# A change to a kernel

A Trainium2 kernel in raw Bass. Each change is traced through the code before it is run; then its result is given, and at the end why.

## The inputs

From the reference program:

~~~python
kernel_name = 'mk_gnn_preln_d4_gnn_r16_4f8170'
~~~

The reference program's inputs, by name, type and shape:

~~~text
x: float32 [625, 512]
src: int32 [20000]
dst: int32 [20000]
edge_attr_4: float32 [20000, 4]
edge_attr_64: float32 [20000, 64]
edge_attr_8: float32 [20000, 8]
edge_type_8: int32 [20000]
edge_weight: float32 [20000]
L0_gnn_W: float32 [512, 1024]
L0_gnn_b: float32 [512]
L1_gnn_basis0: float32 [4, 512, 512]
L1_gnn_comp0: float32 [8, 4]
L1_gnn_bias0: float32 [512]
L1_gnn_loop0: float32 [512, 512]
L1_gnn_basis1: float32 [4, 512, 512]
L1_gnn_comp1: float32 [8, 4]
L1_gnn_bias1: float32 [512]
L1_gnn_loop1: float32 [512, 512]
L2_gnn_W_up0: float32 [128, 128]
L2_gnn_W_up1: float32 [128, 128]
L2_gnn_W_mlp1: float32 [8, 64]
L2_gnn_W_mlp2: float32 [64, 64]
L2_gnn_W_mlp3: float32 [64, 64]
L2_gnn_W_mlp4: float32 [64, 512]
L2_gnn_W_out0: float32 [256, 128]
L2_gnn_W_out1: float32 [256, 128]
L3_gnn_W1: float32 [1088, 512]
L3_gnn_b1: float32 [512]
L3_gnn_W2: float32 [512, 512]
L3_gnn_b2: float32 [512]
L3_gnn_W3: float32 [1024, 512]
L3_gnn_b3: float32 [512]
L3_gnn_W4: float32 [512, 512]
L3_gnn_b4: float32 [512]
L3_gnn_gamma: float32 [512]
L3_gnn_beta: float32 [512]
~~~

## The kernel

This version passes the check below. Parts that the changes do not touch are left out, as marked.

~~~python
import numpy as np
import concourse.bass as bass
from concourse import mybir
from contextlib import ExitStack
FP32 = mybir.dt.float32
BF16 = mybir.dt.bfloat16
FP16 = mybir.dt.float16
I32 = mybir.dt.int32
U32 = mybir.dt.uint32
ALU = mybir.AluOpType
ACT = mybir.ActivationFunctionType
AX = mybir.AxisListType
P = 128
NODES, D, EDGES = 625, 512, 20000
NB, BN = 5, 125
# ... lines 16 to 18 left out
SG = TG * P
TH = TG // 2
HG = TH * P
RING = 4
NH = (EDGES + NB * (HG - 1)) // HG
NG = -(-NH // 2)
NH = 2 * NG
NT = NG * TG
RECORD = 80
A64, A8, SMALL, SRC, DST = 0, 64, 72, 77, 78
Y, WEIGHT = 0, 4
RELS, BASES = 8, 4
MUL, HID = 128, 64
CELL = 16
BUCKETS = NB * (P // CELL)
# ... lines 34 to 40 left out
BESIDE = (58, 72)
BATCH = 8
PW = NB * P
COEFS = 2 * BASES
# ... lines 45 to 51 stand in the diff
class Program:
    def __init__(self, nc, args, out):
        self.nc, self.inp, self.out = nc, args, out
        self.keep = ExitStack()
    def sb(self, name, shape, dt=FP32, ctx=None):
        return (ctx or self.keep).enter_context(self.nc.sbuf_tensor(name, shape, dt))
def constants(pg):
    nc = pg.nc
    pg.iota_free = pg.sb("iota_free", [P, P])
    pg.iota_src = pg.sb("iota_src", [P, PW], FP16)
    pg.iota_lane = pg.sb("iota_lane", [P, PT], BF16)
    pg.iota16 = pg.sb("iota16", [P, P], BF16)
    pg.lane_no = pg.sb("lane_no", [P, 1])
    pg.ident = pg.sb("ident", [P, P])
    pg.ones = pg.sb("ones", [P, P])
    pg.ident16 = pg.sb("ident16", [P, P], BF16)
    pg.before = pg.sb("before", [P, P])
    pg.ones16 = pg.sb("ones16", [P, 1], BF16)
    pg.ln2 = pg.sb("ln2", [P, 1])
    pg.log_bias = pg.sb("log_bias", [P, 1])
    pg.share_bias = pg.sb("share_bias", [P, 1])
    pg.record = pg.sb("slot_record", [P, NT, 4])
    pg.src_row = pg.sb("src_row", [P, NT], U32)
    pg.dst_in_block = pg.sb("dst_in_block", [P, NT])
    pg.block_of_tile = pg.sb("block_of_tile", [P, NT])
    pg.block_of_half = pg.sb("block_of_half", [1, NH], I32)
    pg.slot_row = pg.sb("slot_row", [EP, EC], U32)
    pg.x = pg.sb("x", [BN, NB, D])
    pg.x_stats = pg.sb("x_stats", [BN, NB, 6])
    pg.h_room = pg.sb("h", [P, NB, D])
    pg.h = pg.h_room[0:BN, :, :]
    pg.hT = pg.sb("hT", [P, D // P, NODES])
    pg.iota_twice = pg.hT[:, :, :].rearrange("p f n -> p (f n)")[:, PT:2 * PT].bitcast(BF16)\
        .rearrange("p (t j) -> p t j", j=2)
    pg.sorted = nc.dram_tensor("sorted_records", [NT * P, RECORD], FP32).ap()
    pg.pair_keep, pg.pair_once = ExitStack(), ExitStack()
    pg.pairs = pg.sb("pairs", [P, NB, COEFS + 1, PW], ctx=pg.pair_keep)
    pg.edge_record = pg.sb("edge_record", [P, LANDED, RECORD], ctx=pg.pair_keep)
    pg.last_ends = pg.sb("last_ends", [EP, EARLY - FIRST, 2], ctx=pg.pair_keep)
    pg.pair_src = pg.sb("pair_src", [P, PT], ctx=pg.pair_once)
    pg.pair_cell = pg.sb("pair_cell", [P, PT, CELL], BF16, pg.pair_once)
    pg.pair_high = pg.sb("pair_high", [P, PT, COEFS + 1], BF16, pg.pair_once)
    pg.pair_rest = pg.sb("pair_rest", [P, PT, COEFS], FP16, pg.pair_once)
    pg.pair_lane = pg.sb("pair_lane", [EP, EC], BF16, pg.pair_once)
    pg.pair_tile = pg.sb("pair_tile", [EP, EC], BF16, pg.pair_once)
    pg.key_part = pg.sb("key_part", [EP, 2, EC], FP16, pg.pair_once)
    pg.weight_part = pg.sb("weight_part", [EP, 3, EC], ctx=pg.pair_once)
    pg.weight_16 = pg.sb("edge_weight_16", [EP, 2, EC], BF16, pg.pair_once)
    pg.late_ends = pg.sb("late_ends", [EP, FIRST, 2], ctx=pg.pair_once)
    pg.column_of_item = pg.sb("column_of_item", [1, NI], I32, pg.pair_once)
    room = pg.pairs[:, :, :, :].rearrange("p s n d -> p (s n d)")
    late, rank, empty = (EC - EARLY) * RECORD, EC * BUCKETS, NT * RECORD // 5
    pg.late_record = room[0:EP, 0:late].rearrange("p (j r) -> p j r", r=RECORD)
    pg.bucket_rank = room[0:EP, late:late + rank].rearrange("p (b j) -> p b j", j=EC)
    pg.blank = room[:, late + rank:late + rank + empty]
    halves = room[0:EP, late + rank + empty:late + rank + empty + rank].bitcast(BF16)
    pg.first_in_row = halves[:, 0:rank].rearrange("p (b j) -> p b j", j=EC)
    pg.bucket_mine = halves[:, rank:2 * rank].rearrange("p (b j) -> p b j", j=EC)
    used = late + rank + empty + rank
    pg.bucket_slot = room[0:EP, used:used + rank].rearrange("p (b j) -> p b j", b=BUCKETS)
    pg.emptied = pg.keep.enter_context(nc.semaphore("emptied"))
    pg.x_in = pg.keep.enter_context(nc.semaphore("x_in"))
    pg.record_in = pg.keep.enter_context(nc.semaphore("late_record_in"))
    pg.scattered = pg.keep.enter_context(nc.semaphore("record_scattered"))
    pg.late_scattered = pg.keep.enter_context(nc.semaphore("late_record_scattered"))
    pg.arrived = [pg.keep.enter_context(nc.semaphore(f"arrived{b}")) for b in range(RING * TG)]
    pg.landed = [0] * (RING * TG)
    with nc.semaphore("filled") as filled, nc.Block() as block:
        @block.gpsimd
        def _(pool):
# ... lines 122 to 125 left out
            nc.gpsimd.iota(pg.iota_src[:, :], [[BN, NB], [1, P]], base=0, channel_multiplier=0,
                           allow_small_or_imprecise_dtypes=True)
            nc.gpsimd.iota(pg.iota16[:, :], [[1, P]], base=0, channel_multiplier=0,
                           allow_small_or_imprecise_dtypes=True)
            nc.gpsimd.iota(pg.lane_no[:, :], [[1, 1]], base=0, channel_multiplier=1,
                           allow_small_or_imprecise_dtypes=True)
            nc.gpsimd.memset(pg.ln2[:, :], float(np.log(2.0)))
            nc.gpsimd.memset(pg.log_bias[:, :], LOG_BIAS)
            nc.gpsimd.memset(pg.share_bias[:, :], SHARE_BIAS)
            nc.gpsimd.memset(pg.ones16[:, :], 1.0)
            nc.gpsimd.memset(pg.ident[:, :], 0.0).then_inc(filled, 1)
            nc.gpsimd.memset(pg.ones[:, :], 1.0).then_inc(filled, 1)
            pool.wait_ge(filled, 2)
# ... lines 139 to 142 left out
            nc.gpsimd.affine_select(out=pg.before[:, :], in_=pg.ones[:, :], compare_op=ALU.is_gt, fill=0.0,
                                    base=0, pattern=[[1, P]], channel_multiplier=-1)
def place_edges(pg):
    nc = pg.nc
    with ExitStack() as ctx:
# ... lines 148 to 158 left out
        total = pg.sb("total", [P, BUCKETS], ctx=ctx)
# ... lines 160 to 207 left out
        def _(pool):
# ... lines 209 to 226 left out
            for n in range(2):
                pool.wait_ge(sem["weight_part"], n + 1)
                rest = weight if n == 0 else pg.weight_part[:, 2, :]
# ... lines 230 to 271 left out
            def link(ins):
                done[0] += 1
                ins.then_inc(sem["chain"], 1)
                dve.wait_ge(sem["chain"], done[0])
# ... lines 276 to 374 left out
def order_pairs(pg):
    nc = pg.nc
    names_ps = pg.pair_once.enter_context(nc.psum_tensor("pair_names_ps", [P, 512], FP32))
    pg.names = names_ps[:, :].bitcast(BF16)[:, 0:PW]
    x_mv = pg.sb("x_mv", [BN, NB, 2], ctx=pg.pair_once)
    x_sd = pg.sb("x_sd", [BN, NB], ctx=pg.pair_once)
    pg.x_rs = pg.sb("x_rs", [BN, NB], ctx=pg.pair_once)
    pg.x_nmr = pg.sb("x_nmr", [BN, NB], ctx=pg.pair_once)
    with ExitStack() as ctx:
# ... lines 384 to 406 left out
        pg.minus_src = room_T[:, PT * COEFS:PT * (COEFS + 1)]
# ... lines 408 to 413 left out
        RELS_IN_ORDER = (6, 7, 0, 1, 2, 3, 4, 5)
# ... lines 415 to 417 left out
        lanes_hot, keys_hot, weights_hot, rests_hot, free, zeroed, placed, comp_in, chain = (
            ctx.enter_context(nc.semaphore(n)) for n in (
                "pair_lanes_hot", "pair_keys_hot", "pair_weights_hot", "pair_rests_hot", "pair_hot_free", "pair_zeroed", "pair_placed",
                "pair_comp_in", "pair_chain"))
# ... lines 422 to 428 left out
        x_chain, x_var, x_root = (ctx.enter_context(nc.semaphore(f"x_{n}")) for n in ("chain", "var", "root"))
# ... lines 430 to 521 left out
            def link(ins):
                done[0] += 1
                ins.then_inc(chain, 1)
                dve.wait_ge(chain, done[0])
# ... lines 526 to 634 left out
        last = pg.nc.scalar.copy(pg.edge_record[0:EP, begin:begin + ends.shape[1], column], ends[:, :, n])
# ... lines 636 to 643 left out
        rest = pg.sb("cell_rest", [P, 2, 2, COEFS, CELL], FP16, ctx)
        ps = [ctx.enter_context(nc.psum_tensor(f"pairs_ps{h}", [P, 6, 256], FP32)) for h in range(2)]
        names = pg.names
        first_hot, off_made, second_hot, cells_made, used, added = (
            ctx.enter_context(nc.semaphore(f"pairs_{n}"))
            for n in ("first_hot", "off_made", "second_hot", "cells_made", "used", "added"))
# ... lines 650 to 740 left out
def gather_sems(pg, ctx, tag, ring=2):
# ... lines 742 to 744 left out
    sems["before"] = list(pg.landed)
# ... lines 746 to 748 left out
def normalize(pg, tag, columns=None, sp_work=None, pool_work=None, pe_work=None, halves=False, room=None, stats=None):
# ... lines 750 to 754 left out
        mv = pg.sb(f"{tag}_mv", [BN, NB, 2], ctx=ctx)
        sd = pg.sb(f"{tag}_sd", [BN, NB], ctx=ctx)
        rs = pg.sb(f"{tag}_rs", [BN, NB], ctx=ctx)
        nmr = pg.sb(f"{tag}_nmr", [BN, NB], ctx=ctx)
        ps = [ctx.enter_context(nc.psum_tensor(f"{tag}_ps{i}", [P, D // P, P], FP32)) for i in range(2)]
        chain, var, root, scaled, normed, turned, high_made, taken = (
            ctx.enter_context(nc.semaphore(f"{tag}_{n}"))
            for n in ("chain", "var", "root", "scaled", "normed", "turned", "high_made", "taken"))
# ... lines 763 to 834 left out
def accumulate(nc, out, pairs):
    for n, (lhsT, rhs) in enumerate(pairs):
        last = nc.tensor.matmul(out, lhsT, rhs, start=(n == 0), stop=(n == len(pairs) - 1))
    return last
def nodes_of(b):
    return slice(b * BN, (b + 1) * BN)
# ... lines 841 to 843 left out
UT = 2 * TG
class ConvLoad:
    def __init__(self, pg, ctx):
        self.full = pg.sb("conv_w", [P, 4, D], ctx=ctx)
        self.w_in, self.w_split = (ctx.enter_context(pg.nc.semaphore(f"conv_{n}")) for n in ("w_in", "w_split"))
# ... lines 849 to 855 left out
        self.bias = pg.sb("conv_bias", [BN, CONVS, D], ctx=ctx)
# ... lines 857 to 887 left out
        bias = pg.sb("bias0", [BN, D], ctx=ctx)
        total = pg.sb("total0", [BN, D], ctx=ctx)
        totalT = pg.sb("total0T", [P, 2, 4, BN], BF16, ctx)
        count = pg.sb("count0", [BN, NB], ctx=ctx)
        share = pg.sb("share0", [BN, NB], ctx=ctx)
        count_ps = ctx.enter_context(nc.psum_tensor("count_ps", [P, D], FP32))
        bias_in, counted, made, scaled, turned, high, low, out_made, added, biased, split, chain = (
            ctx.enter_context(nc.semaphore(f"first_{n}")) for n in (
                "bias_in", "counted", "made", "scaled", "turned", "high", "low", "out_made", "added", "biased",
                "split", "chain"))
# ... lines 898 to 906 left out
        turn_ps = [ctx.enter_context(nc.psum_tensor(f"mean_turn{n}", [P, 4, P], FP32)) for n in range(2)]
        out_ps = [ctx.enter_context(nc.psum_tensor(f"first_out{n}", [P, D], FP32)) for n in range(2)]
# ... lines 909 to 1010 left out
            def link(ins):
                done[0] += 1
                ins.then_inc(chain, 1)
                dve.wait_ge(chain, done[0])
# ... lines 1015 to 1058 left out
def relation_conv(pg, c, room, stats):
# ... lines 1060 to 1062 left out
    CU = LANDED // (2 * UT)
# ... lines 1064 to 1161 left out
            def turn(u):
                pe.wait_ge(low_made, u + 1)
                if u >= 1:
                    pe.wait_ge(turned_taken, u)
                for t in range(UT):
                    last = nc.tensor.transpose(halves_ps[:, t * P:(t + 1) * P],
                                               parts[:, t, :, :].rearrange("p n a -> p (n a)"), pg.ident16[:, :])
                last.then_inc(turned_made, 1)
# ... lines 1170 to 1217 left out
            def take(u):
                act.wait_ge(turned_made, u + 1)
                if u >= 1:
                    act.wait_ge(stored, 16 * u)
                nc.scalar.copy(turned[:, :], halves_ps[:, :]).then_inc(turned_taken, 1)
# ... lines 1223 to 1253 left out
            def link(ins):
                done[0] += 1
                ins.then_inc(chain, 1)
                dve.wait_ge(chain, done[0])
# ... lines 1258 to 1334 left out
def message_pass(pg, tag, tableU, total, room, later):
# ... lines 1336 to 1339 left out
    with ExitStack() as ctx:
# ... lines 1341 to 1358 left out
        factor_ps = ctx.enter_context(nc.psum_tensor("u_factor_ps", [P, 512], FP32))
# ... lines 1360 to 1369 left out
        def upper(x):
            return x.bitcast(BF16)[..., 1::2]
# ... lines 1372 to 1450 left out
            def scatter(g, h, k):
                t = g * TG + k
                if k % TH == 0 and g >= 1:
                    pe.wait_ge(summed, 2 * (g - 1) + k // TH + 1)
                if k == 0:
                    pe.wait_ge(hot_ready, g + 1)
                pe.wait_ge(msg_dve, t + 1 + TG)
                pe.wait_ge(msg_act, t + 1)
                nc.tensor.matmul(sum_ps[k // TH][0:BN, 0:D], hot[:, g % HOTS * TG + k, :], msg[:, k, 0:D],
                                 start=(k % TH == 0), stop=(k % TH == TH - 1))
                nc.tensor.matmul(sum_ps[k // TH][0:BN, D:M], hot[:, g % HOTS * TG + k, :], msg[:, k, D:M],
                                 start=(k % TH == 0), stop=(k % TH == TH - 1)).then_inc(scattered, 1)
# ... lines 1463 to 1479 left out
        def _(act):
# ... lines 1481 to 1485 left out
            def vector_paths(g, h, k):
                t = g * TG + k
                act.wait_ge(t12_ready, t + 1)
                for m, at in enumerate((0, 2, 3, 4)):
                    of = slice(MUL, 2 * MUL) if m else slice(0, MUL)
                    last = nc.scalar.activation(msg[:, k, at * MUL:(at + 1) * MUL], t12[:, k % 2, of], ACT.Copy,
                                                scale=pg.record[:, bass.ds(t, 1), Y + m])
# ... lines 1493 to 1513 left out
        def _(dve):
# ... lines 1515 to 1527 left out
            def turn(g, r, k):
                for b in (r * TG + k, r * TG + k + 1):
                    dve.wait_ge(sems["arrived"][b], sems["before"][b] + g // RING * 16 + 16)
                nc.vector.tensor_tensor(
                    turned[:, k:k + 2, :, :],
                    got[:, r * TG + k:r * TG + k + 2, MUL:D].rearrange("p k (m u) -> p k m u", m=3),
                    factors[:, g * TG + k:g * TG + k + 2, :].rearrange("p k (m a) -> p k m a", a=1)
                    .broadcast_to([P, 2, 3, MUL]), ALU.mult).then_inc(turned_made, 1)
# ... lines 1536 to 1573 left out
            dve.sem_inc(sems["gather_free"], RING * TG)
            dve.sem_inc(msg_dve, TG)
            dve.sem_inc(scattered, 2 * TG)
# ... lines 1577 to 1579 left out
            nc.vector.tensor_tensor(w4_parts[:, :, 1, :], w4[:, :, :], w4_parts[:, :, 0, :],
                                    ALU.subtract).then_inc(parts_made, 1)
            dve.wait_ge(held, 1)
            hot_group(0)
            hid3_low_part(0, 0)
            for k in (0, 2):
# ... lines 1586 to 1592 stand in the diff
    bias2 = later.bias2
    got, sems, attr_in = gathers.got, gathers.sems, gathers.attr_in
    attrT, dst_all = gathers.attrT, gathers.dst_all
    with ExitStack() as ctx:
        hot = pg.sb("e_hot", [P, 2 * TG, P], BF16, ctx)
        hotT = pg.sb("e_hotT", [BN, 2, SG], BF16, ctx)
        off_lane = pg.sb("e_off_lane", [BN, 2, SG], BF16, ctx)
        offs_made = ctx.enter_context(nc.semaphore("e_offs_made"))
        first = pg.sb("e_first", [P, 2, 4, SG], ctx=ctx)
        first_low = pg.sb("e_first_low", [P, 2, 4, SG], BF16, ctx)
        msg_low = pg.sb("e_msg_low", [P, 2, 2, D], BF16, ctx)
# ... lines 1604 to 1610 stand in the diff
         mish1_ready, low1, two_ready, two_biased, grown2, widened2, logged2, den2_ready, mish2_ready,
         low2, added) = (
            ctx.enter_context(nc.semaphore(f"e_{n}")) for n in (
                "hot_ready", "scattered", "hotT_ready", "pre_ready", "grown1", "widened1",
                "logged1", "den1_ready", "mish1_ready", "low1", "two_ready", "two_biased", "grown2",
                "widened2", "logged2", "den2_ready", "mish2_ready", "low2", "added"))
        block = ctx.enter_context(nc.Block())
        def upper(x):
            return x.bitcast(BF16)[..., 1::2]
        def steps(eng, body):
            def group(g, r, at):
                for u in range(2):
                    body(2 * g + u, g, r, u, at)
            group_by_group(eng, group)
        def ahead_of(at):
            return at + 2 < NG
        @block.sync
        def _(sp):
            def attributes(g, h):
                sp.wait_ge(pre_ready, 2 * g - 2 + 2 * RING)
                gathers.attributes(pg, sp, g, h)
# ... lines 1632 to 1634 left out
            for i in range(len(loads)):
# ... lines 1636 to 1638 left out
                for to, src in loads[i]:
                    sp.dma_start(to, src).then_inc(later.tail_in, 16)
            with sp.Fori(len(loads), NG // 2) as i:
# ... lines 1642 to 1644 left out
        def _(pool):
            def low_of_first(n, r, u):
                pool.wait_ge(mish1_ready, n + 1 + 2)
                full = first[:, r % 2, 2 * u:2 * u + 2, :]
# ... lines 1649 to 1654 stand in the diff
            def body(n, g, r, u, at):
                if at + 2 < NG or (at + 2 == NG and u == 0):
                    low_of_first(n + AHEAD - 1, r + 1 + u, 1 - u)
                if at + RING < NG:
                    if u == 0:
                        pool.wait_ge(pre_ready, 2 * (g + RING) + 2)
                        gathers.rows(pg, pool, g + RING, r)
                    gathers.gather(pg, table_src, r, 2 * u)
                    gathers.gather(pg, table_src, r, 2 * u + 1)
                low_of_second(n, u)
            for g in range(2, RING):
                gathers.rows(pg, pool, g, g)
# ... lines 1667 to 1672 left out
        def _(pe):
            def first_layer(n, g, r, u):
                h = r % 2
                blocks = [nc.tensor.value_load(pg.block_of_half[0:1, bass.ds(2 * g + half, 1)], min_val=0,
# ... lines 1677 to 1684 left out
                for i in range(2):
                    f = 2 * u + i
                    cols = slice(f * P, (f + 1) * P)
                    ps = pre_ps[u][:, i, :]
# ... lines 1689 to 1696 left out
                    for k in range(TG):
                        for part in range(2):
                            last = nc.tensor.matmul(pre_ps[u][:, i, k * P:(k + 1) * P],
# ... lines 1700 to 1702 left out
            def second_layer(n, g, r, u, i):
# ... lines 1704 to 1706 left out
                tile = slice(k * P, (k + 1) * P)
                pairs = []
                for f in range(4):
                    high, low = upper(first[:, r % 2, f, tile]), first_low[:, r % 2, f, tile]
                    pairs += [(high, w2[:, 0, f, :]), (high, w2[:, 1, f, :]), (low, w2[:, 0, f, :])]
                accumulate(nc, two_ps[:, i, :], pairs).then_inc(two_ready, 1)
            def scatter(n, g, r, u):
                pe.wait_ge(low2, n + 1 + 2)
                pe.wait_ge(hot_ready, g + 1)
                pe.wait_ge(added, n + 1)
                for i in range(2):
                    for part, half in enumerate((upper(act2[:, u, i, :]), msg_low[:, u, i, :])):
# ... lines 1719 to 1737 stand in the diff
                act.wait_ge(pre_ready, n + 1 + 2 * RING)
                act.wait_ge(mish1_ready, n - 1 + 2)
                nc.scalar.activation(act1[:, u, :, :], pre_ps[u][:, :, :], ACT.Exp).then_inc(grown1, 1)
            def grow2(n, u):
                act.wait_ge(two_biased, 2 * n + 2 + 2)
                act.wait_ge(scattered, n - 1 + 2)
                nc.scalar.activation(act2[:, u, :, :], lin2[:, u, :, :], ACT.Exp).then_inc(grown2, 1)
            def log1(n, u):
                act.wait_ge(widened1, n + 1)
                nc.scalar.activation(act1[:, u, :, :], act1[:, u, :, :], ACT.Ln, scale=LOG_SCALE,
                                     bias=pg.log_bias[:, 0:1]).then_inc(logged1, 1)
            def log2(n, u):
                act.wait_ge(widened2, n + 1)
                nc.scalar.activation(act2[:, u, :, :], act2[:, u, :, :], ACT.Ln, scale=LOG_SCALE,
                                     bias=pg.log_bias[:, 0:1]).then_inc(logged2, 1)
            def share1(n, u):
                act.wait_ge(logged1, n + 1)
                nc.scalar.activation(act1[:, u, :, :], act1[:, u, :, :], ACT.Exp, scale=-1.0,
                                     bias=pg.share_bias[:, 0:1]).then_inc(den1_ready, 1)
            def share2(n, u):
                act.wait_ge(logged2, n + 1)
                nc.scalar.activation(act2[:, u, :, :], act2[:, u, :, :], ACT.Exp, scale=-1.0,
                                     bias=pg.share_bias[:, 0:1]).then_inc(den2_ready, 1)
# ... lines 1761 to 1773 left out
            def hot_columns(g, h):
                act.wait_ge(attr_in[h], (g - h) * 16 + 32)
                act.wait_ge(pre_ready, 2 * g - 2 + 2 * RING)
                nc.scalar.activation(off_lane[:, h, :], dst_all[:, h, :], ACT.Abs,
                                     bias=gathers.minus_lane[:, 0:1]).then_inc(offs_made, 1)
                act.wait_ge(offs_made, g + 1)
                nc.scalar.activation(hotT[:, h, :], off_lane[:, h, :], ACT.Relu, bias=pg.ones[0:BN, 0:1],
                                     scale=-1.0).then_inc(hotT_ready, 1)
# ... lines 1782 to 1792 left out
        def _(dve):
# ... lines 1794 to 1800 left out
            def widen1(n, u):
                dve.wait_ge(grown1, n + 1)
                nc.vector.scalar_tensor_tensor(out=act1[:, u, :, :], in0=act1[:, u, :, :], scalar=2.0,
                                               in1=act1[:, u, :, :], op0=ALU.add, op1=ALU.mult).then_inc(widened1, 1)
            def widen2(n, u):
                dve.wait_ge(grown2, n + 1)
                nc.vector.scalar_tensor_tensor(out=act2[:, u, :, :], in0=act2[:, u, :, :], scalar=2.0,
                                               in1=act2[:, u, :, :], op0=ALU.add, op1=ALU.mult).then_inc(widened2, 1)
            def final1(n, g, r, u):
                dve.wait_ge(den1_ready, n + 1)
                dve.wait_ge(two_ready, 4 * g - 4 + 4 * 2)
                nc.vector.scalar_tensor_tensor(out=first[:, r % 2, 2 * u:2 * u + 2, :], in0=act1[:, u, :, :], scalar=1.0,
                                               in1=pre_ps[u][:, :, :], op0=ALU.subtract, op1=ALU.mult,
                                               reverse0=True).then_inc(mish1_ready, 1)
            def bias(n, u, i):
                dve.wait_ge(mish2_ready, n - 1 + 2)
                dve.wait_ge(two_ready, 2 * n + i + 1 + 4 * 2)
                nc.vector.tensor_tensor(lin2[:, u, i, :], two_ps[:, i, :], bias2[:, :], ALU.add)\
                    .then_inc(two_biased, 1)
            def final2(n, u):
                dve.wait_ge(den2_ready, n + 1)
# ... lines 1822 to 1827 stand in the diff
                dve.wait_ge(added, n + 2)
                into = total[:, bass.ds(at, 1), :].rearrange("p a d -> p (a d)")
                nc.vector.tensor_tensor(into, into, sum_ps[u][0:BN, :], ALU.add).then_inc(added, 1)
            def body(n, g, r, u, at):
                more = ahead_of(at)
                last = at == NG - 1 and u == 1
# ... lines 1834 to 1836 left out
                if at + 2 < NG or (at + 2 == NG and u == 0):
# ... lines 1838 to 1916 left out
EDGE_LOADS, TAIL_LOADS = 9, 7
def up_rows(pg, room, table):
    nc = pg.nc
    with ExitStack() as ctx:
# ... lines 1921 to 1923 left out
        w_in, made, taken = (ctx.enter_context(nc.semaphore(f"up_{n}")) for n in ("w_in", "made", "taken"))
# ... lines 1925 to 1970 left out
            def turn(b):
                if b >= 2:
                    pe.wait_ge(first_taken, b - 1)
                    pe.wait_ge(second_taken, b - 1)
                for f in range(8):
                    last = nc.tensor.transpose(turn_ps[b % 2][f // 4][:, f % 4, 0:BN],
                                               total[:, b, f * P:(f + 1) * P], pg.ident[0:BN, 0:BN])
                last.then_inc(turned, 1)
# ... lines 1979 to 2003 left out
            def link(ins):
                done[0] += 1
                ins.then_inc(chain, 1)
                dve.wait_ge(chain, done[0])
            def take(b):
                dve.wait_ge(turned, b + 1)
                if b >= 2:
                    dve.wait_ge(made, b - 1)
                nc.vector.tensor_copy(totalT[:, b % 2, 4:8, :], turn_ps[b % 2][1][:, :, 0:BN]).then_inc(second_taken, 1)
# ... lines 2013 to 2064 left out
def edge_tables(pg, later, table, by_dst, w_attr, w_attr_rest, w2, gathers, total):
    nc = pg.nc
    pg.dst_row = nc.dram_tensor("dst_row", [NG, SG], BF16).ap()
    with ExitStack() as ctx:
# ... lines 2069 to 2073 left out
        turn_ps = ctx.enter_context(nc.psum_tensor("dst_turn_ps", [P, 2, P], FP32))
        dst_made, dst_taken, src_made, src_high, src_taken, to_made, to_taken, to_high, w_high, stored, table_stored, cleared = (
# ... lines 2076 to 2146 left out
        def _(sp):
            sp.wait_ge(dst_taken, 1)
            to = pg.dst_row.rearrange("g (k p) -> (g k) p", p=P)
            for n, (t0, size) in enumerate(spans):
                sp.dma_start(to[t0:t0 + size, :], dst_turned[0:size, n, :]).then_inc(stored, 16)
            for g in range(2):
                gathers.attributes(pg, sp, g, g)
            for b in range(NB):
                sp.wait_ge(src_taken, b + 1)
                sp.dma_start(table[nodes_of(b), :], rows[:, b, :, :].rearrange("p a d -> p (a d)"))\
                    .then_inc(table_stored, 16)
                if b == 1:
                    sp.wait_ge(stored, 16 * 2)
# ... lines 2160 to 2169 stand in the diff
        stats = pg.sb("f_stats", [BN, NB, 6], ctx=ctx)
        mv = pg.sb("f_mv", [BN, NB, 2], ctx=ctx)
# ... lines 2172 to 2232 stand in the diff
                nc.gpsimd.tensor_tensor(pg.h[:, b, :], pg.h[:, b, :], b4, ALU.add).then_inc(h_ready, 1)
            for b in range(NB):
                nc.gpsimd.tensor_tensor(pg.x[:, b, :], pg.x[:, b, :], beta, ALU.add).then_inc(x_ready, 1)
        @block.scalar
# ... lines 2237 to 2268 stand in the diff
            def link(ins):
# ... lines 2270 to 2324 stand in the diff
                sp.wait_ge(final, b + 1)
                sp.dma_start(pg.out[nodes_of(b), :], pg.x[:, b, :]).then_inc(stored, 16)
            sp.wait_ge(stored, 16 * NB)
def layer3(pg, later):
    nc = pg.nc
    normalize(pg, "n3", stats=pg.x_stats)
    table = nc.dram_tensor("src_table", [NODES, 2 * D], BF16).ap()
    with ExitStack() as ctx:
        total = pg.sb("total3", [BN, NB, D], ctx=ctx)
        with ExitStack() as edges:
            by_dst = pg.sb("by_dst", [BN, NB, 2, D], BF16, edges)
            w_attr = pg.sb("w_attr", [P, D], BF16, edges)
            w_attr_rest = pg.sb("w_attr_rest", [P, D], BF16, edges)
# ... lines 2338 to 2345 stand in the diff
        layer2(pg, later)
        layer3(pg, later)
STAGES = [constants, place_edges, order_pairs, build_pairs, layers_0_and_1, layers_2_and_3]
OUT_SHAPE = (NODES, D)
# ... lines 2350 to 2355 left out
def kernel(**inputs):
# ... lines 2357 to 2371 left out
    result = run_bass_kernel_spmd(nc, [arrays], core_ids=[0])
    return result.results[0]["out_0_dram"]
~~~

## The check

Each version is built for the chip and then run in the instruction-level simulator with its race detector on. The run must end, and the outputs must be finite and agree with the reference within bounds. A version can fail by a data race, a semaphore race, a deadlock, NaN or inf, wrong values, a read of memory that it has not written, or a refusal by the build. The simulator fills memory that was never written with NaN and refuses most reads of bytes that still belong to an earlier tile.

## Change 1, to the kernel above

~~~diff
--- before.py
+++ after.py
@@ -45,7 +45,6 @@
 NAMED = 0x3F80
 SILU_2MOM = 1.679177
 EPS = 1e-5
-LIMIT = 20.0
 LOG_SCALE = 0.75 * 2.0 ** -64
 LOG_BIAS = 2.0 * LOG_SCALE
 SHARE_BIAS = float(np.log(2.0) + np.log(LOG_SCALE))
@@ -1586,7 +1585,7 @@
                 turn(0, 0, k)
             inner(0, 0)
             group_by_group(dve, body)
-def edge_mlp_pass(pg, table_src, by_dst, w_attr, w_attr_rest, w2, later, gathers, total):
+def edge_mlp_pass(pg, table_src, by_dst, w_attr, w_attr_rest, w2, later, gathers, total, pre_ps):
     nc = pg.nc
     UNITS = 2 * NG
     AHEAD = 4
@@ -1604,7 +1603,6 @@
         act1 = pg.sb("e_act1", [P, 2, 2, SG], ctx=ctx)
         act2 = pg.sb("e_act2", [P, 2, 2, D], ctx=ctx)
         lin2 = pg.sb("e_lin2", [P, 2, 2, D], ctx=ctx)
-        pre_ps = [ctx.enter_context(nc.psum_tensor(f"e_pre_ps{n}", [P, 2, SG], FP32)) for n in range(2)]
         two_ps = ctx.enter_context(nc.psum_tensor("e_two_ps", [P, 2, D], FP32))
         sum_ps = [ctx.enter_context(nc.psum_tensor(f"e_sum_ps{n}", [P, D], FP32)) for n in range(2)]
         (hot_ready, scattered, hotT_ready, pre_ready, grown1, widened1, logged1, den1_ready,
@@ -1649,6 +1647,8 @@
                 nc.gpsimd.tensor_tensor(first_low[:, r % 2, 2 * u:2 * u + 2, :], full, upper(full),
                                         ALU.subtract).then_inc(low1, 1)
             def low_of_second(n, u):
+                if n >= UNITS - 2:
+                    return
                 pool.wait_ge(mish2_ready, n + 1 + 2)
                 nc.gpsimd.tensor_tensor(msg_low[:, u, :, :], act2[:, u, :, :], upper(act2[:, u, :, :]),
                                         ALU.subtract).then_inc(low2, 1)
@@ -1719,19 +1719,31 @@
                         last = nc.tensor.matmul(sum_ps[u][:, :], hot[:, (r % 2) * TG + 2 * u + i, :],
                                                 half, start=(i == 0 and part == 0), stop=(i == 1 and part == 1))
                 last.then_inc(scattered, 1)
+            def own_part(b):
+                ps = pre_ps[b // 2][0:BN, b % 2, :]
+                for f in range(4):
+                    nc.tensor.matmul(ps, pg.hT[:, f, nodes_of(b)], later.big[:, 0, f, :], start=(f == 0), stop=False)
             def body(n, g, r, u, at):
                 second_layer(n, g, r, u, 0)
-                if at >= 1:
+                if 1 <= at < NG - 2:
                     scatter(n - 2, g - 1, (r - 1) % RING, u)
                 second_layer(n, g, r, u, 1)
+                if at >= NG - 2:
+                    scatter(n - 2, g - 1, (r - 1) % RING, u)
                 if ahead_of(at):
                     first_layer(n + AHEAD, g + 2, (r + 2) % RING, u)
             pe.sem_inc(pre_ready, 2 * RING)
             for n in range(AHEAD):
                 first_layer(n, n // 2, n // 2, n % 2)
             steps(pe, body)
-            for u in range(2):
-                scatter(UNITS - 2 + u, NG - 1, (NG - 1) % RING, u)
+            pe.wait_ge(mish1_ready, UNITS + 2)
+            pe.wait_ge(later.tail_in, 16 * TAIL_LOADS)
+            own_part(0)
+            own_part(1)
+            scatter(UNITS - 2, NG - 1, (NG - 1) % RING, 0)
+            own_part(2)
+            scatter(UNITS - 1, NG - 1, (NG - 1) % RING, 1)
+            own_part(3)
         @block.scalar
         def _(act):
             def grow1(n, u):
@@ -1822,6 +1834,11 @@
                 nc.vector.scalar_tensor_tensor(out=act2[:, u, :, :], in0=act2[:, u, :, :], scalar=1.0,
                                                in1=lin2[:, u, :, :], op0=ALU.subtract, op1=ALU.mult,
                                                reverse0=True).then_inc(mish2_ready, 1)
+                if n >= UNITS - 2:
+                    dve.wait_ge(mish2_ready, n + 1 + 2)
+                    dve.wait_ge(scattered, n - 1 + 2)
+                    nc.vector.tensor_tensor(msg_low[:, u, :, :], act2[:, u, :, :], upper(act2[:, u, :, :]),
+                                            ALU.subtract).then_inc(low2, 1)
             def add(n, u):
                 at = nc.vector.value_load(pg.block_of_half[0:1, bass.ds(n, 1)], min_val=0, max_val=NB - 1)
                 dve.wait_ge(scattered, n + 1 + 2)
@@ -2160,10 +2177,10 @@
                     for g in range(2):
                         gathers.destinations(pg, sp, g, g)
             sp.wait_ge(table_stored, 16 * NB)
-def node_tail(pg, later, total):
+def node_tail(pg, later, total, pre_ps):
     nc = pg.nc
     with ExitStack() as ctx:
-        totalT = pg.sb("total3T", [P, 2, 4, BN], ctx=ctx)
+        totalT = pg.sb("total3T", [P, 3, 4, BN], ctx=ctx)
         uT = pg.sb("u_nodesT", [P, 2, 4, BN], ctx=ctx)
         u = pg.sb("u_nodes", [BN, NB, D], ctx=ctx)
         e = pg.sb("e_nodes", [BN, NB, D], ctx=ctx)
@@ -2172,61 +2189,62 @@
         sd = pg.sb("f_sd", [BN, NB], ctx=ctx)
         rs = pg.sb("f_rs", [BN, NB], ctx=ctx)
         nmr = pg.sb("f_nmr", [BN, NB], ctx=ctx)
-        turn_ps = [ctx.enter_context(nc.psum_tensor(f"tail_turn{n}", [P, 4, P], FP32)) for n in range(2)]
-        u_ps = [ctx.enter_context(nc.psum_tensor(f"tail_u{n}", [P, D], FP32)) for n in range(2)]
-        u_turn_ps = [ctx.enter_context(nc.psum_tensor(f"tail_ut{n}", [P, 4, P], FP32)) for n in range(2)]
-        out_ps = [ctx.enter_context(nc.psum_tensor(f"tail_out{n}", [P, D], FP32)) for n in range(2)]
-        (turned, taken, made, clamped, grown, mish_chain, shared, mished, u_turned, u_taken, out_made, summed,
-         h_ready, x_ready, var, root, scaled, normed, chain, final, stored) = (
+        turn_ps = [ctx.enter_context(nc.psum_tensor(f"tail_turn{n}", [P, 4, P], FP32)) for n in range(3)]
+        last_ps = ctx.enter_context(nc.psum_tensor("tail_last", [P, D], FP32))
+        node_ps = [pre_ps[b // 2][0:BN, b % 2, :] for b in range(NB - 1)] + [last_ps[0:BN, :]]
+        (turned, taken, made, biased, grown, widened, logged, shared, mished, u_turned, u_taken,
+         out_made, summed, h_ready, x_ready, var, root, scaled, normed, chain, final, stored) = (
             ctx.enter_context(nc.semaphore(f"tail_{n}")) for n in (
-                "turned", "taken", "made", "clamped", "grown", "mish_chain", "shared", "mished", "u_turned", "u_taken",
-                "out_made", "summed", "h_ready", "x_ready", "var", "root", "scaled", "normed", "chain", "final",
-                "stored"))
+                "turned", "taken", "made", "biased", "grown", "widened", "logged", "shared", "mished", "u_turned",
+                "u_taken", "out_made", "summed", "h_ready", "x_ready", "var", "root", "scaled", "normed", "chain",
+                "final", "stored"))
         b3, b4, gamma, beta = (later.rows[:, n, :] for n in range(4))
-        batches = [range(0, NB - 1), range(NB - 1, NB)]
         block = ctx.enter_context(nc.Block())
         @block.tensor
         def _(pe):
             def turn(b):
-                if b >= 2:
-                    pe.wait_ge(taken, b - 1)
+                if b >= 3:
+                    pe.wait_ge(taken, b - 2)
                 for f in range(4):
-                    last = nc.tensor.transpose(turn_ps[b % 2][:, f, 0:BN], total[:, b, f * P:(f + 1) * P],
+                    last = nc.tensor.transpose(turn_ps[b % 3][:, f, 0:BN], total[:, b, f * P:(f + 1) * P],
                                                pg.ident[0:BN, 0:BN])
                 last.then_inc(turned, 1)
             def first(b):
-                if b >= 2:
-                    pe.wait_ge(clamped, b - 1)
-                for f in range(4):
-                    nc.tensor.matmul(u_ps[b % 2][0:BN, :], pg.hT[:, f, nodes_of(b)], later.big[:, 0, f, :],
-                                     start=(f == 0), stop=False)
-                if b + 1 < NB:
-                    turn(b + 1)
                 pe.wait_ge(taken, b + 1)
                 for f in range(4):
-                    last = nc.tensor.matmul(u_ps[b % 2][0:BN, :], totalT[:, b % 2, f, :], later.big[:, 1, f, :],
+                    last = nc.tensor.matmul(node_ps[b], totalT[:, b % 3, f, :], later.big[:, 1, f, :],
                                             start=False, stop=(f == 3))
                 last.then_inc(made, 1)
-            def second(b):
+            def turn_u(b):
                 pe.wait_ge(mished, b + 1)
-                if b >= 2:
-                    pe.wait_ge(u_taken, b - 1)
+                if b < 3:
+                    pe.wait_ge(taken, b + 3)
+                else:
+                    pe.wait_ge(u_taken, b - 2)
                 for f in range(4):
-                    last = nc.tensor.transpose(u_turn_ps[b % 2][:, f, 0:BN], u[:, b, f * P:(f + 1) * P],
+                    last = nc.tensor.transpose(turn_ps[(NB + b) % 3][:, f, 0:BN], u[:, b, f * P:(f + 1) * P],
                                                pg.ident[0:BN, 0:BN])
                 last.then_inc(u_turned, 1)
-                if b >= 2:
-                    pe.wait_ge(summed, b - 1)
+            def second(b):
                 pe.wait_ge(u_taken, b + 1)
-                accumulate(nc, out_ps[b % 2][0:BN, :], [(uT[:, b % 2, f, :], later.big[:, 2, f, :])
-                                                        for f in range(4)]).then_inc(out_made, 1)
-            turn(0)
-            pe.wait_ge(later.tail_in, 16 * TAIL_LOADS)
-            first(0)
-            for b in range(1, NB):
+                pe.wait_ge(biased, b + 1)
+                accumulate(nc, node_ps[b], [(uT[:, b % 2, f, :], later.big[:, 2, f, :])
+                                            for f in range(4)]).then_inc(out_made, 1)
+            for b in range(3):
+                turn(b)
+            for f in range(4):
+                nc.tensor.matmul(node_ps[NB - 1], pg.hT[:, f, nodes_of(NB - 1)], later.big[:, 0, f, :],
+                                 start=(f == 0), stop=False)
+            for b in range(NB):
                 first(b)
-                second(b - 1)
-            second(NB - 1)
+                if b + 3 < NB:
+                    turn(b + 3)
+                elif b >= 3:
+                    turn_u(b - 3)
+            for b in range(NB):
+                second(b)
+                if b + 2 < NB:
+                    turn_u(b + 2)
         @block.gpsimd
         def _(pool):
             for b in range(NB):
@@ -2237,32 +2255,45 @@
         def _(act):
             def take(b):
                 act.wait_ge(turned, b + 1)
+                if b >= 3:
+                    act.wait_ge(made, b - 2)
+                nc.scalar.copy(totalT[:, b % 3, :, :], turn_ps[b % 3][:, :, 0:BN]).then_inc(taken, 1)
+            def take_u(b):
+                act.wait_ge(u_turned, b + 1)
                 if b >= 2:
-                    act.wait_ge(made, b - 1)
-                nc.scalar.copy(totalT[:, b % 2, :, :], turn_ps[b % 2][:, :, 0:BN]).then_inc(taken, 1)
-            def mish(b):
-                act.wait_ge(clamped, b + 1)
-                nc.scalar.activation(e[:, b, :], e[:, b, :], ACT.Exp).then_inc(mish_chain, 1)
-                act.wait_ge(mish_chain, 3 * b + 1)
-                nc.scalar.activation(e[:, b, :], e[:, b, :], ACT.Square, bias=pg.ones[0:BN, 0:1]).then_inc(mish_chain, 1)
-                act.wait_ge(mish_chain, 3 * b + 2)
-                nc.scalar.activation(e[:, b, :], e[:, b, :], ACT.Ln, bias=pg.ones[0:BN, 0:1]).then_inc(mish_chain, 1)
-                act.wait_ge(mish_chain, 3 * b + 3)
+                    act.wait_ge(out_made, b - 1)
+                nc.scalar.copy(uT[:, b % 2, :, :], turn_ps[(NB + b) % 3][:, :, 0:BN]).then_inc(u_taken, 1)
+            def grow(b):
+                act.wait_ge(biased, b + 1)
+                nc.scalar.activation(e[:, b, :], u[:, b, :], ACT.Exp).then_inc(grown, 1)
+            def share(b):
+                act.wait_ge(widened, b + 1)
+                nc.scalar.activation(e[:, b, :], e[:, b, :], ACT.Ln, scale=LOG_SCALE,
+                                     bias=pg.log_bias[0:BN, 0:1]).then_inc(logged, 1)
+                act.wait_ge(logged, b + 1)
                 nc.scalar.activation(e[:, b, :], e[:, b, :], ACT.Exp, scale=-1.0,
-                                     bias=pg.ln2[0:BN, 0:1]).then_inc(shared, 1)
-            take(0)
-            take(1)
-            for b in range(NB):
-                mish(b)
+                                     bias=pg.share_bias[0:BN, 0:1]).then_inc(shared, 1)
+            def spread(b):
+                act.wait_ge(var, b + 1)
+                nc.scalar.sqrt(sd[:, b:b + 1], sd[:, b:b + 1]).then_inc(root, 1)
+            def norm(b):
+                act.wait_ge(scaled, b + 1)
+                nc.scalar.activation(e[:, b, :], e[:, b, :], ACT.Identity, bias=nmr[:, b:b + 1],
+                                     scale=rs[:, b:b + 1]).then_inc(normed, 1)
+            for b in range(3):
+                take(b)
+            for b in range(NB):
+                grow(b)
+                if b >= 3:
+                    take_u(b - 3)
+                share(b)
+                if b + 3 < NB:
+                    take(b + 3)
+            for b in range(NB):
                 if b + 2 < NB:
-                    take(b + 2)
-            for n, blocks in enumerate(batches):
-                act.wait_ge(var, n + 1)
-                nc.scalar.sqrt(sd[:, blocks.start:blocks.stop], sd[:, blocks.start:blocks.stop]).then_inc(root, 1)
-                act.wait_ge(scaled, n + 1)
-                for b in blocks:
-                    nc.scalar.activation(e[:, b, :], e[:, b, :], ACT.Identity, bias=nmr[:, b:b + 1],
-                                         scale=rs[:, b:b + 1]).then_inc(normed, 1)
+                    take_u(b + 2)
+                spread(b)
+                norm(b)
         @block.vector
         def _(dve):
             done = [0]
@@ -2270,55 +2301,46 @@
                 done[0] += 1
                 ins.then_inc(chain, 1)
                 dve.wait_ge(chain, done[0])
-            def clamp(b):
+            def bias(b):
                 dve.wait_ge(made, b + 1)
-                link(nc.vector.tensor_tensor(u[:, b, :], u_ps[b % 2][0:BN, :], b3, ALU.add))
-                nc.vector.tensor_scalar(e[:, b, :], u[:, b, :], LIMIT, None, ALU.min).then_inc(clamped, 1)
-            def second(b):
+                nc.vector.tensor_tensor(u[:, b, :], node_ps[b], b3, ALU.add).then_inc(biased, 1)
+            def widen(b):
+                dve.wait_ge(grown, b + 1)
+                nc.vector.scalar_tensor_tensor(out=e[:, b, :], in0=e[:, b, :], scalar=2.0, in1=e[:, b, :],
+                                               op0=ALU.add, op1=ALU.mult).then_inc(widened, 1)
+            def mish(b):
                 dve.wait_ge(shared, b + 1)
+                dve.wait_ge(biased, b + 1)
                 nc.vector.scalar_tensor_tensor(out=u[:, b, :], in0=e[:, b, :], scalar=1.0, in1=u[:, b, :],
                                                op0=ALU.subtract, op1=ALU.mult, reverse0=True).then_inc(mished, 1)
-                dve.wait_ge(u_turned, b + 1)
-                if b >= 2:
-                    dve.wait_ge(out_made, b - 1)
-                nc.vector.tensor_copy(uT[:, b % 2, :, :], u_turn_ps[b % 2][:, :, 0:BN]).then_inc(u_taken, 1)
             def rest(b):
                 dve.wait_ge(out_made, b + 1)
                 dve.wait_ge(h_ready, b + 1)
                 dve.wait_ge(mished, b + 1)
-                link(nc.vector.tensor_tensor(e[:, b, :], out_ps[b % 2][0:BN, :], pg.h[:, b, :], ALU.add))
-                dve.sem_inc(summed, 1)
+                link(nc.vector.tensor_tensor(e[:, b, :], node_ps[b], pg.h[:, b, :], ALU.add))
                 link(nc.vector.bn_stats(out=stats[:, b, :], in_=e[:, b, :]))
                 link(nc.vector.bn_aggr(out=mv[:, b, :], in_=stats[:, b, :]))
-            def variance(blocks):
-                at = slice(blocks.start, blocks.stop)
-                nc.vector.tensor_scalar(sd[:, at], mv[:, at, 1], EPS, None, ALU.add).then_inc(var, 1)
-            def factors(n, blocks):
-                at = slice(blocks.start, blocks.stop)
-                dve.wait_ge(root, n + 1)
-                link(nc.vector.reciprocal(rs[:, at], sd[:, at]))
-                nc.vector.scalar_tensor_tensor(out=nmr[:, at], in0=mv[:, at, 0], scalar=-1.0, in1=rs[:, at],
-                                               op0=ALU.mult, op1=ALU.mult).then_inc(scaled, 1)
+                nc.vector.tensor_scalar(sd[:, b:b + 1], mv[:, b, 1:2], EPS, None, ALU.add).then_inc(var, 1)
+                dve.wait_ge(root, b + 1)
+                link(nc.vector.reciprocal(rs[:, b:b + 1], sd[:, b:b + 1]))
+                nc.vector.scalar_tensor_tensor(out=nmr[:, b:b + 1], in0=mv[:, b, 0:1], scalar=-1.0,
+                                               in1=rs[:, b:b + 1], op0=ALU.mult, op1=ALU.mult).then_inc(scaled, 1)
             def result(b):
                 dve.wait_ge(normed, b + 1)
                 dve.wait_ge(x_ready, b + 1)
                 link(nc.vector.tensor_tensor(e[:, b, :], e[:, b, :], gamma, ALU.mult))
                 nc.vector.tensor_tensor(pg.x[:, b, :], pg.x[:, b, :], e[:, b, :], ALU.add).then_inc(final, 1)
-            clamp(0)
-            for b in range(1, NB):
-                clamp(b)
-                second(b - 1)
-                if b >= 2:
-                    rest(b - 2)
-            second(NB - 1)
-            rest(NB - 2)
-            variance(batches[0])
-            factors(0, batches[0])
-            rest(NB - 1)
-            variance(batches[1])
-            factors(1, batches[1])
-            for b in range(NB):
-                result(b)
+            bias(0)
+            for b in range(NB):
+                widen(b)
+                if b + 1 < NB:
+                    bias(b + 1)
+                mish(b)
+            for b in range(NB):
+                rest(b)
+                if b >= 1:
+                    result(b - 1)
+            result(NB - 1)
         @block.sync
         def _(sp):
             for b in range(NB):
@@ -2338,8 +2360,9 @@
             w2 = pg.sb("w2", [P, 2, 4, D], BF16, edges)
             gathers = EdgeGathers(pg, edges)
             edge_tables(pg, later, table, by_dst, w_attr, w_attr_rest, w2, gathers, total)
-            edge_mlp_pass(pg, table, by_dst, w_attr, w_attr_rest, w2, later, gathers, total)
-        node_tail(pg, later, total)
+            pre_ps = [ctx.enter_context(nc.psum_tensor(f"e_pre_ps{n}", [P, 2, SG], FP32)) for n in range(2)]
+            edge_mlp_pass(pg, table, by_dst, w_attr, w_attr_rest, w2, later, gathers, total, pre_ps)
+        node_tail(pg, later, total, pre_ps)
 def layers_2_and_3(pg):
     with ExitStack() as ctx:
         later = LaterWeights(pg, ctx)
~~~

### Trace

1. Hunks in order.
 - `LIMIT` removed.
 - `edge_mlp_pass` takes `pre_ps` and drops its own `e_pre_ps`.
 - Pool `low_of_second` returns for `n >= UNITS - 2`.
 - PE: `own_part` added; the scatter moves after the second `second_layer` for the last two groups; new tail with waits on `mish1_ready` and `tail_in`.
 - DVE `final2` writes `msg_low` and increments `low2` for the last two units.
 - `node_tail`: three `turn_ps`, `last_ps`, `node_ps` over `pre_ps`, `totalT` with 3 slots, new semaphores, rewritten PE, ACT and DVE streams.
 - `layer3` allocates `pre_ps` in the outer context.

2. `LIMIT`: its only printed use, `clamp`, is deleted. The new mish uses log(0.75·2^-64·(e²+2e)+bias), the form the edge pass already uses, so large e is scaled down before `Ln`. Closed on the printed code.

3. PSUM space. `TG` is 4, since `k` runs over `(0, 2)` with pairs and `UT = 2 * TG` fits a 1024-column room; hence SG = 512. Each `pre_ps` is [P, 2, 512] fp32, two banks, so four in all. Edge pass: 4 + `two_ps` 2 + `sum_ps` 2 = 8. Tail: 4 + three `turn_ps` + `last_ps` = 8. The Trainium skill gives 8 banks of 2 KiB per partition, so both fit exactly. `pre_ps` is created after `edge_tables` has run, so that function's PSUM is not squeezed.

4. Sizes of the loop: HG = 256, NH = (20000 + 1275)//256 = 83, NG = 42, UNITS = 84. The last two units are n = 82 and 83 (group 41). The moved scatters belong to `at` 40 and 41, bodies n = 80 to 83. The test `at < NG - 2` agrees with `ahead_of`.

5. Does `n >= UNITS - 2` evaluate where n comes from a `Fori`? `group_by_group` is left out. `scatter` in `message_pass` already tests `g >= 1` on a group index, so some comparison of this kind is built today; whether on a loop register is not shown. No verdict is rested on it. For statically unrolled last groups the split is Pool for n ≤ 81, DVE for 82 and 83.

6. `low2` now has two incrementing engines. Pool: `low_of_second(n)` waits `mish2_ready >= n + 3` and increments `low2`. DVE: `final2(82)` waits `mish2_ready >= 85` and `scattered >= 82 - 1 + 2 = 83`, then increments `low2`. The consumer is `pe.wait_ge(low2, n + 1 + 2)`, primed by 2. For scatter(81) the wait is 84: 2 primed plus 82 increments, meant to be Pool's n = 0..81. Can DVE's increment for 82 come before Pool's for 81?

7. What DVE has seen at that moment: `scattered >= 83` with 2 primed means scatters 0..80. Scatter(80) waited `low2 >= 83`, so Pool's increments 0..80 are ordered before. Pool's 81 is not in that set: scatter(81) stands in PE body n = 83, after `second_layer(83, ...)`. `mish2_ready >= 85` counts DVE's own increments only.

8. Other routes from Pool's 81 to DVE's 82. `bias(82)` waits `mish2_ready` and `two_ready`; `two_ready` comes from PE `second_layer(82)`, whose operands are `first` and `first_low`. Pool's last `low_of_first` is for unit 83, issued in Pool body n = 80 (`at + 2 == NG and u == 0`), before `low_of_second(80)` in program order. So no `low1` wait reaches past Pool's 81. ACT `grow2(82)` waits `scattered >= 83`, again scatter(80). `add(81)` would need scatter(81), but its position in the DVE body is left out; the printed `added` and `scattered` waits do not place it before `final2(82)`.

9. Hence a schedule exists: Pool is slow on `msg_low[:, 1]` of unit 81, DVE finishes unit 82 on `msg_low[:, 0]` and raises `low2` to 84, and scatter(81) on PE passes its wait with Pool's increment still missing. PE then may read `msg_low[:, 1]` while Pool writes it. The wait for 84 can be met by either engine's increment. Before the change all these increments came from one engine in order. The data hazard on `msg_low[:, 1]` follows from the same confusion of increments.

10. The remaining `low2` waits: scatter(82) needs 85 and scatter(83) needs 86. 86 is the full total, so the last is sound. DVE's write of `msg_low[:, 1]` at 83 waits `scattered >= 84`, scatter(81), so it follows PE's read. Its write at 82 follows scatter(80), the previous reader of half 0.

11. `own_part`: `mish1_ready >= 86` is 84 `final1` plus 2 primed, so every DVE read of `pre_ps` is over; `den1_ready` puts ACT's `grow1` earlier still. Each `ps` is a separate bank, so `start=(f == 0)` clears only its own bits, and `first` adds with `start=False`. `later.big` is covered by `tail_in >= 16 * TAIL_LOADS`, now waited earlier; the tail begins after that block.

12. Does the moved scatter cause a cycle? `second_layer(82, 1)` needs the `two_ps` half freed by `bias(81, 1)`, which waits `mish2_ready >= 82` (units up to 79). Scatter(80) then needs `low2` of Pool 80, and `final2(82)` needs scatter(80), already ahead of it in PE. No cycle.

13. Tail, PE buffers: `turn_u(b)` uses slot (5 + b) % 3. b = 0 is slot 2, waits `taken >= 3`, which covers turn(2); b = 1 is slot 0, `taken >= 4` covers turn(3); b = 2 is slot 1, `taken >= 5` covers turn(4); b = 3 is slot 2, `u_taken >= 1`; b = 4 is slot 0, `u_taken >= 2`. All are right.

14. Tail progress: PE order is first(0), turn(3), first(1), turn(4), first(2), first(3), turn_u(0), first(4), turn_u(1). turn_u(0) needs mish(0), which stands after bias(1) (`made` 2): met. bias(4) needs first(4), after turn_u(0): met. ACT take_u(0) follows grow(3), which needs bias(3) = first(3): met. take_u(2) needs turn_u(2), after second(0), which needs `u_taken` 1: met. spread(0) waits for rest(0), which needs `out_made` 1, `h_ready` 1 and `mished` 1. No cycle.

15. Tail data: `second(b)` overwrites `node_ps[b]` after `biased >= b + 1`, its DVE reader. `totalT` slot reuse waits `made >= b - 2`; `uT` waits `out_made >= b - 1`. `widen` and `share` chain on `e` by `grown`, `widened`, `logged`, `shared`. `rest` overwrites `e` after `mished`. Removed `summed` waits are not needed since each node block has its own bank.

16. Weighing. Tail, banks and progress close. The open fault is `low2`: Pool's increment for unit 81 and DVE's for unit 82 are unordered while scatter(81) waits for a count either can complete. It is an ordering fault visible whatever the timing, provided the left-out DVE body does not place `add(81)` before `final2(82)`. The dependent read of `msg_low` is the secondary effect. Forecast: the semaphore race is reported.

Verdict before the run: it fails with a semaphore race (chance of passing: 22 in 100).

### Result

The version failed with a semaphore race.

~~~text
SemaphoreRace: DVE (I-30006) increments semaphore 167:e_low2 from 84 to 85 and is not ordered after PE (I-25787)'s wait for it >= 84, which can be met by Pool (I-14462) (incremented it to 84) and also by this update: on hardware the wait may pass after either.
~~~

## Trying a fix

Steps 6 to 9 found it: PE's wait for `low2` >= 84 is scatter(81)'s, Pool's increment to 84 is unit 81's, and DVE's from 84 to 85 is unit 82's. A DVE wait for Pool's increment orders them without another semaphore.

~~~diff
--- before.py
+++ after.py
@@ -1837,4 +1837,5 @@
                 if n >= UNITS - 2:
                     dve.wait_ge(mish2_ready, n + 1 + 2)
+                    dve.wait_ge(low2, n + 2)
                     dve.wait_ge(scattered, n - 1 + 2)
                     nc.vector.tensor_tensor(msg_low[:, u, :, :], act2[:, u, :, :], upper(act2[:, u, :, :]),
~~~

For unit 82 the new wait is for 84, the 2 primed plus Pool's 82 increments; for unit 83 it is 85, which adds DVE's own. Each DVE increment then follows all that PE's earlier waits counted. Pool's unit 81 needs only `mish2_ready` 84, raised before `final2(82)`, and its `low_of_first(83)` is already needed by `second_layer(82)`, so no cycle appears. The risk left is a hidden fault in the rewritten tail or in a left-out line. Chance of passing: 83 in 100.

The patched version passed the check.

The run confirms the cause, and no second fault appeared; nothing was run on a chip. The patch cures the fault: DVE's increments for units 82 and 83 now follow every increment that PE's earlier waits counted. It gives up an overlap, since DVE's subtraction for unit 82 also waits for Pool's unit 81, though only its increment had to. A count of DVE's own for the last two units would leave that subtraction free.

## Why change 1 failed

The rule behind the message is this: a wait for at least a count is safe from an increment it did not count if that increment is ordered after the wait, or after the increments it counted; with neither, it is a race where, as here, that increment can also meet the wait in place of one that it counted. Before the change the printed increments of `low2` came from Pool alone, in program order. On a chip an early pass could let PE read old or half-written low parts in `msg_low[:, 1]`; that outcome is not run.

The trace in hindsight. Steps 6 to 9 decided it, and the message confirms their numbers. Recounted, NH before rounding is 83, NG 42 and UNITS 84. TG = 4 in step 3 was inferred from a left-out definition. The 2 of priming and step 12's freeing of `two_ps` also rest on left-out lines. Step 16's doubt, whether `add(81)` orders DVE's unit 82, is settled: the message says that increment is not ordered after PE's wait. Step 5's doubt is settled too, since the patched version built and passed with those tests in it. The patched version keeps the change's PSUM and tail code as it was, so its pass supports steps 3 and 11 to 15.

To carry over. When a change moves the last few increments of a counting semaphore to another engine, check, for each wait near the handover that does not count the new engine's first increment, that this increment is ordered after that wait, or after the old engine's last increment that it counts.
